# A change to a kernel

A Trainium2 kernel in raw Bass. Each change is traced through the code before it is run; then its result is given, and at the end why.

## The inputs

From the reference program:

~~~python
kernel_name = 'mk_flamingo_gated_d1_seqx_r2_279a30'
~~~

The reference program's inputs, by name, type and shape:

~~~text
x: float32 [8, 512, 512]
ctx_1024: float32 [8, 512, 512]
mask_SxS2_bk1: bool [512, 512]
g_xattn: float32 [1]
g_ffn: float32 [1]
L0_xattn_q_w: float32 [512, 512]
L0_xattn_q_b: float32 [512]
L0_xattn_k_w: float32 [512, 512]
L0_xattn_k_b: float32 [512]
L0_xattn_v_w: float32 [512, 512]
L0_xattn_v_b: float32 [512]
L0_xattn_o_w: float32 [512, 512]
L0_xattn_o_b: float32 [512]
L0_ffn_W_r: float32 [512, 512]
L0_ffn_W_k: float32 [512, 512]
L0_ffn_W_v: float32 [512, 512]
L0_ffn_mu_r: float32 [512]
L0_ffn_mu_k: float32 [512]
~~~

## The kernel

This version passes the check below.

~~~python
from contextlib import ExitStack
import concourse.bass as bass
from concourse import mybir
F32 = mybir.dt.float32
F32R = mybir.dt.float32r
BF16 = mybir.dt.bfloat16
U8 = mybir.dt.uint8
I32 = mybir.dt.int32
ALU = mybir.AluOpType
ACT = mybir.ActivationFunctionType
P = 128
B, S, D = 8, 512, 512
NH, HD = 16, 32
CH = D // P
TT = S // P
GH = P // HD
GROUPS = NH // GH
TILES = GH * TT
EPS = 1e-5
SCALE = 1.0 / float(HD) ** 0.5
MASKED = 2.0 ** 100
RSQRT_MAGIC = float(0x5F3759DF)
NEWTON = 3
PARTS = 3
END = TILES + 1
def parts(kind, n, first, steps=(0, 1, 2)):
    return {first + at: [(kind, n, part)] for part, at in enumerate(steps)}
PE_SIDE = [
    parts("Q", 1, 0) | parts("K", 1, 3) | parts("V", 2, 9, (0, 3, 7)),
    parts("Q", 2, 0) | parts("K", 2, 3) | parts("V", 3, 9, (0, 3, 7)),
    parts("Q", 3, 0) | parts("K", 3, 3) | {s: [("T", n, 0)] for n, s in enumerate((6, 8, 9, 10, 12, 13, 14, 16))},
    parts("Q", 4, 0) | parts("K", 4, 3) | parts("V", 0, 6) | parts("V", 1, 10, (0, 2, 6)),
]
OUT_SIDE = [
    {3: [("Q", 1)], 6: [("K", 1)], END: [("V", 2)]},
    {2: [("R", 0)], 3: [("Q", 2)], 6: [("K", 2)], END: [("V", 3)]},
    {2: [("R", 1)], 3: [("Q", 3)], 6: [("K", 3)]}
    | {s + 1: [("T", n)] for n, s in enumerate((6, 8, 9, 10, 12, 13, 14, 16))},
    {2: [("R", 2)], 3: [("Q", 4)], 6: [("K", 4)], 9: [("V", 0)], END: [("V", 1), ("R", 3)]},
]
PROLOGUE = [("T", n) for n in range(8)] + [("Q", 0), ("K", 0), ("V", 0), ("V", 1)]
NEXT_BATCH = [("T", n) for n in range(8)] + [("Q", 4), ("K", 4), ("V", 0), ("V", 1)]
ORDER = [item for c in range(GROUPS) for item in
         [i[:2] for step in range(END) for i in PE_SIDE[c].get(step, []) if i[2] == 0] + [("R", c)]]
ORDER_LAST = [item for item in ORDER if item not in NEXT_BATCH]
SIDE_BANKS = 3
SIDE_PER_BATCH = len(ORDER)
HI_PER_BATCH, HI_PROLOGUE = (len([i for i in items if i[0] != "V"]) for items in (ORDER, PROLOGUE))
assert SIDE_PER_BATCH % SIDE_BANKS == 0
SM_RING, P_RING, S_BANKS = 4, 4, 2
HEAD = 1
DMA_HEAD = 16
STACK_DMAS = 6
UNIT = 256
UM = UNIT // P
def build(nc, x, ctx_in, mask, g_xattn, g_ffn, wq, bq, wk, bk, wv, bv, wo, bo, wr, wkk, wvv, mur, muk, ident_d, out, ctx_dram):
    keep = ExitStack()
    stage1 = ExitStack()
    stage2 = ExitStack()
    def sem(name):
        return keep.enter_context(nc.semaphore(name))
    def sb(stack, name, shape, dt=F32):
        return stack.enter_context(nc.sbuf_tensor(name, shape, dt))
    with keep:
        banks = [keep.enter_context(nc.psum_tensor(f"bank{i}", [P, 512], F32)) for i in range(8)]
        ident = sb(keep, "ident", [P, P])
        gates = sb(keep, "gates", [P, 2])
        tg = sb(keep, "tg", [P, 2])
        bq_col = sb(keep, "bq_col", [P, CH])
        bq_neg = sb(keep, "bq_neg", [P, CH])
        bk_col = sb(keep, "bk_col", [P, CH])
        mur_col = sb(keep, "mur_col", [P, CH])
        muk_col = sb(keep, "muk_col", [P, CH])
        bv_row = sb(keep, "bv_row", [P, D])
        tgbo = sb(keep, "tgbo", [P, D])
        w1_hi = [sb(stage1, f"w{n}_hi", [P, CH, D], F32R) for n in "qkv"]
        w1_lo = [sb(stage1, f"w{n}_lo", [P, CH, D], F32R) for n in "qkv"]
        act_hi = [sb(stage1, f"{n}T_hi", [P, CH, S], F32R) for n in ("x", "c")]
        act_lo = [sb(stage1, f"{n}T_lo", [P, CH, S], F32R) for n in ("x", "c")]
        nat = [sb(stage1, f"{n}_nat", [P, TT, D]) for n in ("x", "c")]
        qk_hi = [sb(stage1, f"{n}_hi", [P, S], F32R) for n in "qk"]
        qk_lo = [sb(stage1, f"{n}_lo", [P, S], F32R) for n in "qk"]
        stack = [[sb(stage1, f"{n}_stack{s}", [3 * HD, GH, S], F32R) for n in "qk"] for s in range(2)]
        v_sb = sb(stage1, "v_sb", [P, TT, D])
        pT = sb(stage1, "pT", [P, GH, TT, S])
        neg_s = sb(stage1, "neg_s", [P, SM_RING, S])
        probs = sb(stage1, "probs", [P, P_RING, S])
        mask_big = sb(stage1, "mask_big", [P, TT, S], BF16)
        negmax = sb(stage1, "negmax", [P, TILES])
        den = sb(stage1, "den", [P, 2, TILES])
        rden = sb(stage1, "rden", [P, TILES])
        rden_rep = sb(stage1, "rden_rep", [P, TT, GH, HD])
        ctx_sb = sb(stage1, "ctx_sb", [P, 2, S])
        stats = sb(stage1, "stats", [P, TT, 6])
        mv = sb(stage1, "mv", [P, TT, 2])
        var_eps = sb(stage1, "var_eps", [P, TT])
        newton = sb(stage1, "newton", [P, TT])
        rstd = sb(stage1, "rstd", [P, TT])
        mask_u8 = probs[:].rearrange("p r k -> p (r k)").bitcast(U8)[:, 0:TT * S].rearrange("p (t k) -> p t k", t=TT)
        stage1.close()
        w2_hi = [sb(stage2, f"w2{n}_hi", [P, CH, D], F32R) for n in "okrv"]
        w2_lo = [sb(stage2, f"w2{n}_lo", [P, CH, D], F32R) for n in "okrv"]
        w2_raw = sb(stage2, "w2_raw", [P, 2, CH, D])
        c_raw = sb(stage2, "c_raw", [P, 2, CH, UNIT])
        x_in = sb(stage2, "x_in", [P, 2, UM, D])
        x1 = sb(stage2, "x1", [P, 2, UM, D])
        o_sb = sb(stage2, "o_sb", [P, 2, UM, D])
        c_hi = sb(stage2, "c_hi", [P, CH, UNIT], F32R)
        c_lo = sb(stage2, "c_lo", [P, CH, UNIT], F32R)
        xh = sb(stage2, "xh", [P, UM, D])
        xT = sb(stage2, "xT", [P, 2, CH, 1 + UNIT])
        diff = sb(stage2, "diff", [P, CH, UNIT])
        mix = [sb(stage2, f"mix_{n}", [P, CH, UNIT]) for n in "kr"]
        mix_hi = [sb(stage2, f"mix_{n}_hi", [P, CH, UNIT], F32R) for n in "kr"]
        mix_lo = [sb(stage2, f"mix_{n}_lo", [P, CH, UNIT], F32R) for n in "kr"]
        relu = sb(stage2, "relu", [P, UM, D])
        kact = sb(stage2, "kact", [P, UM, D])
        kact_hi = sb(stage2, "kact_hi", [P, CH, UNIT], F32R)
        kact_lo = sb(stage2, "kact_lo", [P, CH, UNIT], F32R)
        recept = sb(stage2, "recept", [P, UM, D])
        stats2 = sb(stage2, "stats2", [P, UM, 6])
        mv2 = sb(stage2, "mv2", [P, UM, 2])
        var_eps2 = sb(stage2, "var_eps2", [P, UM])
        newton2 = sb(stage2, "newton2", [P, UM])
        rstd2 = sb(stage2, "rstd2", [P, UM])
        stage2.close()
        s_bank, pt_bank, pv_bank, side_bank = banks[0:2], banks[2:4], banks[4], banks[5:8]
        k_bank, r_bank, v_bank, o_bank = banks[0:2], banks[2:4], banks[4:6], banks[6:8]
        small_ld = sem("small_ld")
        unused = sem("unused")
        ident_ld = sem("ident_ld")
        mask_ld = sem("mask_ld")
        w_ld = [sem(f"w_ld{n}") for n in range(3)]
        consts = sem("consts")
        mask_done = sem("mask_done")
        w_hi_done, w_lo_done = sem("w_hi_done"), sem("w_lo_done")
        x_ld, c_ld = sem("x_ld"), sem("c_ld")
        bn_done, mv_done, pool_chain, xhat_done = sem("bn_done"), sem("mv_done"), sem("pool_chain"), sem("xhat_done")
        side_mm, side_hi, side_done = sem("side_mm"), sem("side_hi"), sem("side_done")
        stacked = [sem(f"stacked_head{j}") for j in range(GH)]
        s_mm, s_min, p_exp, p_tr = sem("s_mm"), sem("s_min"), sem("p_exp"), sem("p_tr")
        pt_out = [sem("pt_out_dve"), sem("pt_out_act")]
        rden_calc, rden_ready = sem("rden_calc"), sem("rden_ready")
        ctx_st = [sem("ctx_st0"), sem("ctx_st1")]
        w2_ld = [sem("w2_ld0"), sem("w2_ld1")]
        w2_hi_done, w2_lo_done = sem("w2_hi_done"), sem("w2_lo_done")
        c2_ld, x2_ld = [sem("c2_ld0"), sem("c2_ld1")], [sem("x2_ld0"), sem("x2_ld1")]
        c2_hi, c2_lo, xb_done = sem("c2_hi"), sem("c2_lo"), sem("xb_done")
        o_mm, x1_done, bn2_done, mv2_done = sem("o_mm"), sem("x1_done"), sem("bn2_done"), sem("mv2_done")
        pool_chain2, xh_done, t_mm, xT_done, carry_done = (
            sem("pool_chain2"), sem("xh_done"), sem("t_mm"), sem("xT_done"), sem("carry_done"))
        diff_done, mix_done, mixhi_done, mixlo_done = sem("diff_done"), [sem("mixk"), sem("mixr")], [
            sem("mixk_hi"), sem("mixr_hi")], [sem("mixk_lo"), sem("mixr_lo")]
        k_mm, r_mm, v_mm = sem("k_mm"), sem("r_mm"), sem("v_mm")
        relu_done, kact_done, kacthi_done, kactlo_done, recept_done = (
            sem("relu_done"), sem("kact_done"), sem("kacthi_done"), sem("kactlo_done"), sem("recept_done"))
        y_done, o_done = sem("y_done"), sem("o_done")
        out_st = [sem("out_st0"), sem("out_st1")]
        def side_no(b, item):
            if b is None:
                return PROLOGUE.index(item)
            order = ORDER_LAST if isinstance(b, int) and b == B - 1 else ORDER
            return b * SIDE_PER_BATCH + len(PROLOGUE) + order.index(item)
        def side_bank_of(b, item):
            if b is None:
                return side_bank[PROLOGUE.index(item) % SIDE_BANKS]
            order = ORDER_LAST if isinstance(b, int) and b == B - 1 else ORDER
            return side_bank[(len(PROLOGUE) + order.index(item)) % SIDE_BANKS]
        def hi_no(b, item):
            if b is None:
                return PROLOGUE.index(item)
            order = [i for i in (ORDER_LAST if isinstance(b, int) and b == B - 1 else ORDER) if i[0] != "V"]
            return b * HI_PER_BATCH + HI_PROLOGUE + order.index(item)
        def done(number):
            return number + 1 + SIDE_BANKS
        def listed(table, b, c, step):
            return [i for i in table[c].get(step, []) if not (is_last(b) and i[:2] in NEXT_BATCH)]
        def previous_r(b, c):
            return done(side_no(b, ("R", c - 1))) if c else b * SIDE_PER_BATCH + len(PROLOGUE) + SIDE_BANKS
        def is_last(b):
            return isinstance(b, int) and b == B - 1
        def tile_no(b, c, i):
            return b * (GROUPS * TILES) + (c * TILES + i)
        def where(c, i):
            c, i = c + i // TILES, i % TILES
            return c % 2, i // TT, i % TT
        def blocks(bank):
            return bank[:].rearrange("p (a t) -> p a t", a=TT)
        def apart(engine):
            engine.sem_inc(unused, 1)
        block = keep.enter_context(nc.Block())
        @block.sync
        def _(sp):
            def load_nat(b):
                sp.dma_start(nat[0][:], x[bass.ds(b * S, S), :].rearrange("(t p) c -> p t c", p=P)).then_inc(x_ld, 16)
                sp.dma_start(nat[1][:], ctx_in[bass.ds(b * S, S), :].rearrange("(t p) c -> p t c", p=P)).then_inc(c_ld, 16)
            def load_w(n, w):
                sp.dma_start(pT[:, n, :, :], w.rearrange("(a p) e -> p a e", p=P)).then_inc(w_ld[n], 16)
            load_w(0, wq)
            load_nat(0)
            load_w(1, wk)
            sp.dma_start(ident[:], ident_d).then_inc(ident_ld, 16)
            for t, a in ((bq_col, bq), (bk_col, bk), (mur_col, mur), (muk_col, muk)):
                sp.dma_start(t[:], a).then_inc(small_ld, 16)
            sp.dma_start(gates[:, 0:1], g_xattn.to_broadcast([P, 1])).then_inc(small_ld, 16)
            sp.dma_start(gates[:, 1:2], g_ffn.to_broadcast([P, 1])).then_inc(small_ld, 16)
            sp.dma_start(bv_row[:], bv.to_broadcast([P, D])).then_inc(small_ld, 16)
            sp.dma_start(tgbo[:], bo.to_broadcast([P, D])).then_inc(small_ld, 16)
            sp.dma_start(mask_u8, mask.rearrange("(t p) k -> p t k", p=P)).then_inc(mask_ld, 16)
            load_w(2, wv)
            def stack_rows(b, kind, n, bands, source, heads=range(GH)):
                dst = stack[n % 2]["QK".index(kind)]
                for j in heads:
                    for band in bands:
                        sp.dma_start(dst[HD * band:HD * (band + 1), j, :].bitcast(F32),
                                     source[HD * j:HD * (j + 1), :].bitcast(F32)).then_inc(stacked[j], 16)
            def stack_group(b, kind, n):
                if kind == "Q":
                    sp.wait_ge(side_hi, hi_no(b, (kind, n)) + 1)
                    apart(sp)
                    stack_rows(b, kind, n, (0, 1), qk_hi[0])
                sp.wait_ge(side_done, done(side_no(b, (kind, n))))
                apart(sp)
                if kind == "Q":
                    stack_rows(b, kind, n, (2,), qk_lo[0])
                else:
                    for j in range(GH):
                        stack_rows(b, kind, n, (0, 2), qk_hi[1], (j,))
                        stack_rows(b, kind, n, (1,), qk_lo[1], (j,))
            stack_group(None, "Q", 0)
            stack_group(None, "K", 0)
            def batch(b):
                for c in range(GROUPS):
                    for step in range(END + 1):
                        for kind, n in listed(OUT_SIDE, b, c, step):
                            if kind == "Q":
                                sp.wait_ge(s_mm, tile_no(b, c, 0) + HEAD)
                                apart(sp)
                            if kind in "QK":
                                stack_group(b, kind, n)
                            if kind == "R":
                                sp.wait_ge(side_done, done(side_no(b, (kind, n))))
                                apart(sp)
                                sp.dma_start(ctx_dram[bass.ds(b * D + n * P, P), :], ctx_sb[:, n % 2, :]).then_inc(
                                    ctx_st[n % 2], 16)
                    if c == 0 and not is_last(b):
                        sp.wait_ge(side_mm, b * SIDE_PER_BATCH + len(PROLOGUE))
                        apart(sp)
                        load_nat(b + 1)
                    if c == 2 and is_last(b):
                        sp.wait_ge(side_mm, side_no(b, ("K", 3)) + 1)
                        apart(sp)
                        for n, w in enumerate((wo, wkk, wr, wvv)):
                            if n >= 2:
                                sp.wait_ge(w2_lo_done, n - 1)
                            sp.dma_start(w2_raw[:, n % 2], w.rearrange("(a p) e -> p a e", p=P)).then_inc(w2_ld[n % 2], 16)
            with sp.Fori(0, B - 1) as b:
                batch(b)
            batch(B - 1)
            for s in range(2):
                sp.wait_ge(ctx_st[s], 16 * 2 * B + DMA_HEAD)
            def load_unit(b, h):
                sp.dma_start(c_raw[:, h], ctx_dram[bass.ds(b * D, D), :].rearrange("(a p) t -> p a t", p=P)[
                    :, :, h * UNIT:(h + 1) * UNIT]).then_inc(c2_ld[h], 16)
                sp.dma_start(x_in[:, h], x[bass.ds(b * S + h * UNIT, UNIT), :].rearrange(
                    "(m p) c -> p m c", p=P)).then_inc(x2_ld[h], 16)
            load_unit(0, 0)
            load_unit(0, 1)
            def step2(b, h):
                if not is_last(b):
                    sp.wait_ge(c2_lo, b * 2 + h + 1)
                    apart(sp)
                    sp.wait_ge(x1_done, (b * 2 + h + 1) * UM)
                    apart(sp)
                    load_unit(b + 1, h)
                sp.wait_ge(o_done, b * 2 + h + 1 + HEAD)
                apart(sp)
                sp.dma_start(out[bass.ds(b * S + h * UNIT, UNIT), :].rearrange("(m p) c -> p m c", p=P),
                             o_sb[:, h]).then_inc(out_st[h], 16)
            with sp.Fori(0, B - 1) as b:
                step2(b, 0)
                step2(b, 1)
            step2(B - 1, 0)
            step2(B - 1, 1)
            for s in range(2):
                sp.wait_ge(out_st[s], 16 * B + DMA_HEAD)
        @block.tensor
        def _(pe):
            def one_term(part, dst, w_hi, w_lo, r_hi, r_lo, lhs, rhs):
                left, right = ((w_hi, r_lo), (w_lo, r_hi), (w_hi, r_hi))[part]
                for a in range(CH):
                    mm = nc.tensor.matmul(dst, lhs(left, a), rhs(right, a), start=(part == 0 and a == 0),
                                          stop=(part == PARTS - 1 and a == CH - 1))
                return mm
            def three_terms(*operands):
                for part in range(PARTS):
                    mm = one_term(part, *operands)
                return mm
            def side(b, kind, n, part):
                item = (kind, n)
                bank = side_bank_of(b, item)
                if part == 0:
                    pe.wait_ge(side_done, side_no(b, item) + 1)
                if kind == "T":
                    of = 0 if b is None else b + 1
                    if n < TT:
                        pe.wait_ge(xhat_done, of * TT + n + 1)
                    else:
                        pe.wait_ge(c_ld, of * 16 + 16)
                    rows = nat[n // TT][:, n % TT, :]
                    for a in range(CH):
                        mm = nc.tensor.transpose(bank[:, a * P:(a + 1) * P], rows[:, a * P:(a + 1) * P], ident[:])
                if kind in "QK":
                    which = "QK".index(kind)
                    if n in (0, 4) and part == 0:
                        pe.wait_ge(side_done, done(side_no(b, ("T", TT * which + TT - 1))))
                    cols = slice((n % 4) * P, (n % 4 + 1) * P)
                    mm = one_term(part, bank[:], w1_hi[which], w1_lo[which], act_hi[which], act_lo[which],
                                  lambda w, a: w[:, a, cols], lambda r, a: r[:, a, :])
                if kind == "V":
                    share = 2 * PARTS * CH // PARTS
                    for at in range(part * share, (part + 1) * share):
                        k, term, a = at // (PARTS * CH), at // CH % PARTS, at % CH
                        keys = 2 * (n % 2) + k
                        left, right = ((act_hi[1], w1_lo[2]), (act_lo[1], w1_hi[2]), (act_hi[1], w1_hi[2]))[term]
                        mm = nc.tensor.matmul(bank[:, k * UNIT:(k + 1) * UNIT], left[:, a, keys * P:(keys + 1) * P],
                                              right[:, a, n // 2 * UNIT:(n // 2 + 1) * UNIT],
                                              start=(term == 0 and a == 0), stop=(term == PARTS - 1 and a == CH - 1))
                if kind == "R":
                    pe.wait_ge(rden_ready, b * GROUPS + n + 1 + HEAD)
                    for q in range(TT):
                        mm = nc.tensor.transpose(bank[:, q * P:(q + 1) * P],
                                                 rden_rep[:, q].rearrange("p j d -> p (j d)"), ident[:])
                if kind in "TR" or part == PARTS - 1:
                    mm.then_inc(side_mm, 1)
            def scores(b, c, i):
                slot, j, q = where(c, i)
                if i % TT == 0:
                    pe.wait_ge(stacked[j], (b * GROUPS + c + i // TILES + 1) * STACK_DMAS * 16)
                pe.wait_ge(s_min, tile_no(b, c, i) + 1)
                nc.tensor.matmul(s_bank[i % S_BANKS][:], stack[slot][0][:, j, q * P:(q + 1) * P],
                                 stack[slot][1][:, j, :], start=True, stop=True).then_inc(s_mm, 1)
            def transpose_probs(b, c, i):
                pe.wait_ge(p_exp, tile_no(b, c, i) + 1 + SM_RING)
                pe.wait_ge(pt_out[i % 2], b * (GROUPS * TILES // 2) + (c * TILES + i) // 2 + HEAD)
                for a in range(TT):
                    mm = nc.tensor.transpose(pt_bank[i % 2][:, a * P:(a + 1) * P],
                                             probs[:, i % P_RING, a * P:(a + 1) * P], ident[:])
                mm.then_inc(p_tr, 1)
            def context(b, c):
                for s in range(2):
                    pe.wait_ge(pt_out[s], (b * GROUPS + c + 1) * (TILES // 2) + HEAD)
                pe.wait_ge(side_done, previous_r(b, c))
                for a in range(TT):
                    for j in range(GH):
                        head = c * GH + j
                        nc.tensor.matmul(pv_bank[j * HD:(j + 1) * HD, :], v_sb[:, a, head * HD:(head + 1) * HD],
                                         pT[:, j, a, :], start=(a == 0), stop=(a == TT - 1))
            pe.wait_ge(ident_ld, 16)
            for kind, n in PROLOGUE:
                if kind in "QK":
                    pe.wait_ge(w_lo_done, 1 + "QK".index(kind))
                if kind == "V":
                    pe.wait_ge(w_lo_done, 3)
                for part in range(1 if kind == "T" else PARTS):
                    side(None, kind, n, part)
            for i in range(2):
                scores(0, 0, i)
            def batch(b):
                for c in range(GROUPS):
                    for i in range(TILES):
                        if not (is_last(b) and c == GROUPS - 1 and i + 2 >= TILES):
                            scores(b, c, i + 2)
                        for kind, n, part in listed(PE_SIDE, b, c, i):
                            side(b, kind, n, part)
                        transpose_probs(b, c, i)
                    for kind, n, part in listed(PE_SIDE, b, c, TILES):
                        side(b, kind, n, part)
                    context(b, c)
                    side(b, "R", c, 0)
            with pe.Fori(0, B - 1) as b:
                batch(b)
            batch(B - 1)
            def o_proj(b, h):
                u = b * 2 + h
                pe.wait_ge(c2_lo, u + 1)
                pe.wait_ge(x1_done, u * UM)
                for m in range(UM):
                    three_terms(o_bank[m][:], c_hi, c_lo, w2_hi[0], w2_lo[0],
                                lambda w, a: w[:, a, m * P:(m + 1) * P], lambda r, a: r[:, a, :]).then_inc(o_mm, 1)
            def transposes(b, h):
                u = b * 2 + h
                pe.wait_ge(kact_done, u * UM + HEAD)
                for m in range(UM):
                    pe.wait_ge(xh_done, u * UM + m + 1)
                    for a in range(CH):
                        mm = nc.tensor.transpose(k_bank[m][:, a * P:(a + 1) * P], xh[:, m, a * P:(a + 1) * P], ident[:])
                    mm.then_inc(t_mm, 1)
            def k_proj(b, h):
                pe.wait_ge(mixlo_done[0], b * 2 + h + 1)
                for m in range(UM):
                    for half in range(2):
                        n = 2 * m + half
                        mm = three_terms(k_bank[m][:, half * UNIT:(half + 1) * UNIT], w2_hi[1], w2_lo[1],
                                         mix_hi[0], mix_lo[0], lambda w, a: w[:, a, n * P:(n + 1) * P],
                                         lambda r, a: r[:, a, :])
                    mm.then_inc(k_mm, 1)
            def r_proj(b, h):
                u = b * 2 + h
                pe.wait_ge(mixlo_done[1], u + 1)
                pe.wait_ge(recept_done, u * UM + HEAD)
                for m in range(UM):
                    three_terms(r_bank[m][:], mix_hi[1], mix_lo[1], w2_hi[2], w2_lo[2],
                                lambda w, a: w[:, a, m * P:(m + 1) * P], lambda r, a: r[:, a, :]).then_inc(r_mm, 1)
            def v_proj(b, h):
                u = b * 2 + h
                pe.wait_ge(kactlo_done, u + 1 + HEAD)
                pe.wait_ge(y_done, u * UM + HEAD)
                for m in range(UM):
                    three_terms(v_bank[m][:], kact_hi, kact_lo, w2_hi[3], w2_lo[3],
                                lambda w, a: w[:, a, m * P:(m + 1) * P], lambda r, a: r[:, a, :]).then_inc(v_mm, 1)
            pe.wait_ge(w2_lo_done, 4)
            o_proj(0, 0)
            o_proj(0, 1)
            transposes(0, 0)
            def step2(b, h):
                k_proj(b, h)
                r_proj(b, h)
                if h == 0:
                    transposes(b, 1)
                elif not is_last(b):
                    transposes(b + 1, 0)
                v_proj(b, h)
                if not is_last(b):
                    o_proj(b + 1, h)
            with pe.Fori(0, B - 1) as b:
                step2(b, 0)
                step2(b, 1)
            step2(B - 1, 0)
            step2(B - 1, 1)
        @block.scalar
        def _(act):
            act.wait_ge(small_ld, 16 * 8)
            nc.scalar.activation(tg[:], gates[:], ACT.Tanh).then_inc(consts, 1)
            nc.scalar.mul(bq_neg[:], bq_col[:], -SCALE).then_inc(consts, 1)
            def split_w(n):
                act.wait_ge(w_ld[n], 16)
                nc.scalar.mul(w1_hi[n][:], pT[:, n], -SCALE if n == 0 else 1.0).then_inc(w_hi_done, 1)
            def side(b, kind, n):
                item = (kind, n)
                bank = side_bank_of(b, item)
                if kind == "V":
                    return
                if kind == "Q" and n:
                    for copied in stacked:
                        act.wait_ge(copied, (b * GROUPS + n) * STACK_DMAS * 16)
                if kind == "R":
                    act.wait_ge(ctx_st[n % 2], (b * 2 + n // 2) * 16 + DMA_HEAD)
                act.wait_ge(side_mm, side_no(b, item) + 1)
                if kind == "T":
                    t = n % TT
                    nc.scalar.copy(act_hi[n // TT][:, :, t * P:(t + 1) * P], blocks(bank)).then_inc(side_hi, 1)
                if kind in "QK":
                    which = "QK".index(kind)
                    bias = (bq_neg, bk_col)[which][:, n % 4:n % 4 + 1]
                    nc.scalar.activation(qk_hi[which][:], bank[:], ACT.Identity, bias=bias).then_inc(side_hi, 1)
                if kind == "R":
                    nc.scalar.copy(ctx_sb[:, n % 2, :], bank[:]).then_inc(side_hi, 1)
            def exp(b, c, i):
                if i == TILES:
                    act.wait_ge(rden_ready, b * GROUPS + c + HEAD)
                act.wait_ge(s_min, tile_no(b, c, i) + 1 + S_BANKS)
                act.wait_ge(p_tr, tile_no(b, c, i) + 1)
                g = (c + i // TILES) % 2
                k = i % TILES
                nc.scalar.activation(probs[:, i % P_RING, :], neg_s[:, i % SM_RING, :], ACT.Exp,
                                     bias=negmax[:, k:k + 1], scale=-1.0,
                                     accum_out=den[:, g, k:k + 1]).then_inc(p_exp, 1)
            def probs_out(b, c, i):
                _, j, q = where(c, i)
                act.wait_ge(p_tr, tile_no(b, c, i) + 1 + P_RING)
                nc.scalar.copy(pT[:, j, :, q * P:(q + 1) * P], blocks(pt_bank[i % 2])).then_inc(pt_out[1], 1)
            split_w(0)
            for kind, n in PROLOGUE:
                if (kind, n) == ("T", TT):
                    split_w(1)
                if (kind, n) == ("Q", 0):
                    split_w(2)
                side(None, kind, n)
            exp(0, 0, 0)
            def batch(b):
                for c in range(GROUPS):
                    for i in range(TILES):
                        if not (is_last(b) and c == GROUPS - 1 and i + 1 >= TILES):
                            exp(b, c, i + 1)
                        for kind, n in listed(OUT_SIDE, b, c, i):
                            side(b, kind, n)
                        if i % 2:
                            probs_out(b, c, i)
                        if is_last(b) and c == GROUPS - 1 and i in (2, 5, 8, 11):
                            n = (i - 2) // 3
                            act.wait_ge(w2_ld[n % 2], 16 * (n // 2 + 1))
                            nc.scalar.copy(w2_hi[n][:], w2_raw[:, n % 2]).then_inc(w2_hi_done, 1)
                    for kind, n in listed(OUT_SIDE, b, c, END):
                        side(b, kind, n)
            with act.Fori(0, B - 1) as b:
                batch(b)
            batch(B - 1)
            def context_hi(b, h):
                act.wait_ge(c2_ld[h], b * 16 + 16)
                act.wait_ge(o_mm, (b * 2 + h) * UM)
                nc.scalar.copy(c_hi[:], c_raw[:, h]).then_inc(c2_hi, 1)
            def xT_out(b, h):
                u = b * 2 + h
                if h == 1:
                    act.wait_ge(xT_done, u * UM)
                    nc.scalar.copy(xT[:, 1, :, 0:1], xT[:, 0, :, UNIT:UNIT + 1]).then_inc(carry_done, 1)
                for m in range(UM):
                    act.wait_ge(t_mm, u * UM + m + 1)
                    nc.scalar.copy(xT[:, h, :, 1 + m * P:1 + (m + 1) * P], blocks(k_bank[m])).then_inc(xT_done, 1)
            def mixed_hi(b, h, n):
                act.wait_ge(mix_done[n], (b * 2 + h + 1) * CH)
                nc.scalar.copy(mix_hi[n][:], mix[n][:]).then_inc(mixhi_done[n], 1)
            def step2(b, h):
                u = b * 2 + h
                for m in range(UM):
                    act.wait_ge(kact_done, u * UM + HEAD)
                    act.wait_ge(k_mm, u * UM + m + 1)
                    nc.scalar.activation(relu[:, m], k_bank[m][:], ACT.Relu).then_inc(relu_done, 1)
                act.wait_ge(kact_done, (u + 1) * UM + HEAD)
                nc.scalar.copy(kact_hi[:].rearrange("p a t -> p (a t)"),
                               kact[:].rearrange("p m d -> p (m d)")).then_inc(kacthi_done, 1)
                if not is_last(b):
                    context_hi(b + 1, h)
                act.wait_ge(y_done, u * UM + HEAD)
                for m in range(UM):
                    act.wait_ge(r_mm, u * UM + m + 1)
                    nc.scalar.activation(recept[:, m], r_bank[m][:], ACT.Sigmoid).then_inc(recept_done, 1)
                if not (h and is_last(b)):
                    nb, nh = (b, 1) if h == 0 else (b + 1, 0)
                    xT_out(nb, nh)
                    mixed_hi(nb, nh, 0)
                    mixed_hi(nb, nh, 1)
            context_hi(0, 0)
            context_hi(0, 1)
            xT_out(0, 0)
            mixed_hi(0, 0, 0)
            mixed_hi(0, 0, 1)
            with act.Fori(0, B - 1) as b:
                step2(b, 0)
                step2(b, 1)
            step2(B - 1, 0)
            step2(B - 1, 1)
        @block.vector
        def _(dve):
            def split_w(n):
                dve.wait_ge(w_hi_done, n + 1)
                nc.vector.scalar_tensor_tensor(out=w1_lo[n][:], in0=pT[:, n], scalar=-SCALE if n == 0 else 1.0,
                                               in1=w1_hi[n][:], op0=ALU.mult, op1=ALU.subtract).then_inc(w_lo_done, 1)
            def layer_stats(b):
                dve.wait_ge(x_ld, b * 16 + 16)
                dve.wait_ge(mv_done, b * TT)
                dve.wait_ge(xhat_done, b * TT)
                for t in range(TT):
                    nc.vector.bn_stats(stats[:, t, :], nat[0][:, t, :]).then_inc(bn_done, 1)
                for t in range(TT):
                    dve.wait_ge(bn_done, b * TT + t + 1)
                    apart(dve)
                    nc.vector.bn_aggr(mv[:, t, :], stats[:, t, :]).then_inc(mv_done, 1)
            def side(b, kind, n):
                item = (kind, n)
                bank = side_bank_of(b, item)
                if kind == "V":
                    dve.wait_ge(side_mm, side_no(b, item) + 1)
                    cols = slice(n // 2 * UNIT, (n // 2 + 1) * UNIT)
                    nc.vector.tensor_tensor(v_sb[:, 2 * (n % 2):2 * (n % 2) + 2, cols],
                                            bank[:].rearrange("p (k e) -> p k e", k=2),
                                            bv_row[:, None, cols].to_broadcast([P, 2, UNIT]), ALU.add).then_inc(side_done, 1)
                    return
                dve.wait_ge(side_hi, hi_no(b, item) + 1)
                if kind == "T":
                    w, t = n // TT, slice(n % TT * P, (n % TT + 1) * P)
                    nc.vector.tensor_tensor(act_lo[w][:, :, t], blocks(bank), act_hi[w][:, :, t],
                                            ALU.subtract).then_inc(side_done, 1)
                if kind in "QK":
                    which = "QK".index(kind)
                    bias = (bq_neg, bk_col)[which][:, n % 4:n % 4 + 1]
                    nc.vector.scalar_tensor_tensor(out=qk_lo[which][:], in0=bank[:], scalar=bias, in1=qk_hi[which][:],
                                                   op0=ALU.add, op1=ALU.subtract).then_inc(side_done, 1)
                if kind == "R":
                    nc.vector.tensor_tensor(ctx_sb[:, n % 2, :], pv_bank[:], ctx_sb[:, n % 2, :],
                                            ALU.mult).then_inc(side_done, 1)
            def mask_and_min(b, c, i):
                _, _, q = where(c, i)
                k = i % TILES
                dve.wait_ge(s_mm, tile_no(b, c, i) + 1 + HEAD)
                dve.wait_ge(p_exp, tile_no(b, c, i) + 1)
                apart(dve)
                nc.vector.tensor_tensor_reduce(neg_s[:, i % SM_RING, :], s_bank[i % S_BANKS][:], mask_big[:, q, :], 1.0,
                                               3e38, ALU.add, ALU.min, negmax[:, k:k + 1]).then_inc(s_min, 1)
            def probs_out(b, c, i):
                _, j, q = where(c, i)
                dve.wait_ge(p_tr, tile_no(b, c, i) + 1 + P_RING)
                nc.vector.tensor_copy(pT[:, j, :, q * P:(q + 1) * P], blocks(pt_bank[i % 2])).then_inc(pt_out[0], 1)
            def reciprocals(b, c):
                g = b * GROUPS + c
                dve.wait_ge(p_exp, (g + 1) * TILES + SM_RING)
                dve.wait_ge(rden_ready, g + HEAD)
                nc.vector.reciprocal(rden[:], den[:, c % 2, :]).then_inc(rden_calc, 1)
                dve.wait_ge(rden_calc, g + 1)
                src = rden[:].rearrange("p (j q) -> p q j", j=GH)[:, :, :, None].to_broadcast([P, TT, GH, HD])
                nc.vector.tensor_copy(rden_rep[:], src).then_inc(rden_ready, 1)
            layer_stats(0)
            dve.wait_ge(consts, 2)
            nc.vector.tensor_scalar(tgbo[:], tgbo[:], tg[:, 0:1], None, ALU.mult).then_inc(consts, 1)
            split_w(0)
            for kind, n in PROLOGUE:
                if (kind, n) == ("T", TT):
                    split_w(1)
                if (kind, n) == ("V", 0):
                    dve.wait_ge(mask_ld, 16)
                    nc.vector.tensor_scalar(mask_big[:], mask_u8, MASKED, None, ALU.mult).then_inc(mask_done, 1)
                    split_w(2)
                side(None, kind, n)
            dve.wait_ge(mask_done, 1)
            for i in range(2):
                mask_and_min(0, 0, i)
            def batch(b):
                for c in range(GROUPS):
                    for i in range(TILES):
                        if not (is_last(b) and c == GROUPS - 1 and i + 2 >= TILES):
                            mask_and_min(b, c, i + 2)
                        for kind, n in listed(OUT_SIDE, b, c, i):
                            side(b, kind, n)
                        if i % 2 == 0:
                            probs_out(b, c, i)
                        if c == 1 and i == 8 and not is_last(b):
                            layer_stats(b + 1)
                        if is_last(b) and c == GROUPS - 1 and i in (2, 5, 8, 11):
                            n = (i - 2) // 3
                            dve.wait_ge(w2_hi_done, n + 1)
                            nc.vector.tensor_tensor(w2_lo[n][:], w2_raw[:, n % 2], w2_hi[n][:],
                                                    ALU.subtract).then_inc(w2_lo_done, 1)
                    reciprocals(b, c)
                    for kind, n in listed(OUT_SIDE, b, c, END):
                        side(b, kind, n)
            with dve.Fori(0, B - 1) as b:
                batch(b)
            batch(B - 1)
            def context_lo(b, h):
                dve.wait_ge(c2_hi, b * 2 + h + 1)
                nc.vector.tensor_tensor(c_lo[:], c_raw[:, h], c_hi[:], ALU.subtract).then_inc(c2_lo, 1)
            def residual1(b, h):
                u = b * 2 + h
                dve.wait_ge(xb_done, u + 1)
                if not (isinstance(b, int) and b == 0):
                    dve.wait_ge(o_done, u - 1 + HEAD)
                for m in range(UM):
                    dve.wait_ge(o_mm, u * UM + m + 1)
                    nc.vector.scalar_tensor_tensor(out=x1[:, h, m], in0=o_bank[m][:], scalar=tg[:, 0:1],
                                                   in1=x_in[:, h, m], op0=ALU.mult, op1=ALU.add).then_inc(x1_done, 1)
                dve.wait_ge(mv2_done, u * UM)
                dve.wait_ge(xh_done, u * UM)
                for m in range(UM):
                    dve.wait_ge(x1_done, u * UM + m + 1)
                    nc.vector.bn_stats(stats2[:, m, :], x1[:, h, m]).then_inc(bn2_done, 1)
                for m in range(UM):
                    dve.wait_ge(bn2_done, u * UM + m + 1)
                    apart(dve)
                    nc.vector.bn_aggr(mv2[:, m, :], stats2[:, m, :]).then_inc(mv2_done, 1)
            def mixes(b, h):
                u = b * 2 + h
                dve.wait_ge(xT_done, (u + 1) * UM)
                if h == 1:
                    dve.wait_ge(carry_done, b + 1)
                dve.wait_ge(mix_done[1], u * CH)
                nc.vector.tensor_tensor(diff[:], xT[:, h, :, 1:1 + UNIT], xT[:, h, :, 0:UNIT],
                                        ALU.subtract).then_inc(diff_done, 1)
                dve.wait_ge(diff_done, u + 1)
                for n, mu in ((0, muk_col), (1, mur_col)):
                    dve.wait_ge(mixlo_done[n], u)
                    for a in range(CH):
                        nc.vector.scalar_tensor_tensor(out=mix[n][:, a], in0=diff[:, a], scalar=mu[:, a:a + 1],
                                                       in1=xT[:, h, a, 0:UNIT], op0=ALU.mult,
                                                       op1=ALU.add).then_inc(mix_done[n], 1)
                mixed_lo(b, h, 0)
            def mixed_lo(b, h, n):
                dve.wait_ge(mixhi_done[n], b * 2 + h + 1)
                nc.vector.tensor_tensor(mix_lo[n][:], mix[n][:], mix_hi[n][:], ALU.subtract).then_inc(mixlo_done[n], 1)
            def step2(b, h):
                u = b * 2 + h
                more = not (h and is_last(b))
                nb, nh = (b, 1) if h == 0 else (b + 1, 0)
                if more:
                    residual1(nb, nh)
                mixed_lo(b, h, 1)
                dve.wait_ge(kactlo_done, u + HEAD)
                for m in range(UM):
                    dve.wait_ge(relu_done, u * UM + m + 1)
                    nc.vector.scalar_tensor_tensor(out=kact[:, m], in0=k_bank[m][:], scalar=0.0, in1=relu[:, m],
                                                   op0=ALU.max, op1=ALU.mult).then_inc(kact_done, 1)
                dve.wait_ge(kacthi_done, u + 1)
                nc.vector.tensor_tensor(kact_lo[:].rearrange("p a t -> p (a t)"), kact[:].rearrange("p m d -> p (m d)"),
                                        kact_hi[:].rearrange("p a t -> p (a t)"), ALU.subtract).then_inc(kactlo_done, 1)
                if not is_last(b):
                    context_lo(b + 1, h)
                if more:
                    mixes(nb, nh)
                dve.wait_ge(out_st[h], b * 16 + DMA_HEAD)
                for m in range(UM):
                    dve.wait_ge(v_mm, u * UM + m + 1)
                    dve.wait_ge(recept_done, u * UM + m + 1 + HEAD)
                    nc.vector.scalar_tensor_tensor(out=o_sb[:, h, m], in0=v_bank[m][:], scalar=tg[:, 1:2],
                                                   in1=recept[:, m], op0=ALU.mult, op1=ALU.mult).then_inc(y_done, 1)
            dve.wait_ge(c2_ld[0], 16)
            nc.vector.memset(xT[:, 0, :, 0:1], 0.0).then_inc(mask_done, 1)
            dve.wait_ge(mask_done, 2)
            context_lo(0, 0)
            dve.wait_ge(consts, 3)
            dve.wait_ge(o_mm, UM)
            context_lo(0, 1)
            residual1(0, 0)
            mixes(0, 0)
            with dve.Fori(0, B - 1) as b:
                step2(b, 0)
                step2(b, 1)
            step2(B - 1, 0)
            step2(B - 1, 1)
        @block.gpsimd
        def _(pool):
            for ring, length in ((side_done, SIDE_BANKS), (s_min, S_BANKS), (p_exp, SM_RING), (p_tr, P_RING)):
                pool.sem_inc(ring, length)
            for signal in (s_mm, *pt_out, rden_ready, kact_done, y_done, recept_done, kactlo_done, o_done):
                pool.sem_inc(signal, HEAD)
            for signal in (*ctx_st, *out_st):
                pool.sem_inc(signal, DMA_HEAD)
            CHAIN = 3 + 4 * NEWTON
            def inverse_root(base, sem_, var, ve, y, t):
                n = [0]
                def link(ins):
                    n[0] += 1
                    ins.then_inc(sem_, 1)
                    pool.wait_ge(sem_, base + n[0])
                    apart(pool)
                link(nc.gpsimd.tensor_scalar(ve, var, EPS, None, ALU.add))
                link(nc.gpsimd.tensor_scalar(t.bitcast(I32), ve.bitcast(I32), -0.5, RSQRT_MAGIC, ALU.mult, ALU.add))
                link(nc.gpsimd.tensor_copy(y, t))
                for _ in range(NEWTON):
                    link(nc.gpsimd.tensor_tensor(t, y, y, ALU.mult))
                    link(nc.gpsimd.tensor_tensor(t, t, ve, ALU.mult))
                    link(nc.gpsimd.tensor_scalar(t, t, -0.5, 1.5, ALU.mult, ALU.add))
                    link(nc.gpsimd.tensor_tensor(y, y, t, ALU.mult))
            def normalise(b):
                pool.wait_ge(mv_done, (b + 1) * TT)
                apart(pool)
                inverse_root(b * CHAIN, pool_chain, mv[:, :, 1], var_eps[:], rstd[:], newton[:])
                for t in range(TT):
                    nc.gpsimd.tensor_scalar(nat[0][:, t, :], nat[0][:, t, :], mv[:, t, 0:1], rstd[:, t:t + 1],
                                            ALU.subtract, ALU.mult).then_inc(xhat_done, 1)
            normalise(0)
            with pool.Fori(0, B - 1) as b:
                normalise(b + 1)
            def add_bias(b, h):
                pool.wait_ge(x2_ld[h], b * 16 + 16)
                nc.gpsimd.tensor_tensor(x_in[:, h], x_in[:, h], tgbo[:, None, :].to_broadcast([P, UM, D]),
                                        ALU.add).then_inc(xb_done, 1)
            def normalise2(b, h):
                u = b * 2 + h
                pool.wait_ge(mv2_done, (u + 1) * UM)
                apart(pool)
                inverse_root(u * CHAIN, pool_chain2, mv2[:, :, 1], var_eps2[:], rstd2[:], newton2[:])
                pool.wait_ge(t_mm, u * UM)
                apart(pool)
                for m in range(UM):
                    nc.gpsimd.tensor_scalar(xh[:, m], x1[:, h, m], mv2[:, m, 0:1], rstd2[:, m:m + 1],
                                            ALU.subtract, ALU.mult).then_inc(xh_done, 1)
            def step2(b, h):
                u = b * 2 + h
                if not (h and is_last(b)):
                    normalise2(*((b, 1) if h == 0 else (b + 1, 0)))
                if not is_last(b):
                    add_bias(b + 1, h)
                pool.wait_ge(y_done, (u + 1) * UM + HEAD)
                nc.gpsimd.tensor_tensor(o_sb[:, h], o_sb[:, h], x1[:, h], ALU.add).then_inc(o_done, 1)
            pool.wait_ge(consts, 3)
            add_bias(0, 0)
            add_bias(0, 1)
            normalise2(0, 0)
            with pool.Fori(0, B - 1) as b:
                step2(b, 0)
                step2(b, 1)
            step2(B - 1, 0)
            step2(B - 1, 1)
def kernel(x, ctx_1024, mask_SxS2_bk1, g_xattn, g_ffn, L0_xattn_q_w, L0_xattn_q_b, L0_xattn_k_w, L0_xattn_k_b,
           L0_xattn_v_w, L0_xattn_v_b, L0_xattn_o_w, L0_xattn_o_b, L0_ffn_W_r, L0_ffn_W_k, L0_ffn_W_v, L0_ffn_mu_r,
           L0_ffn_mu_k):
    import numpy as np
    import concourse.bacc as bacc
    from concourse.bass_utils import run_bass_kernel_spmd
    def turned(w):
        return np.ascontiguousarray(np.asarray(w).T)
    def columns(v):
        return np.ascontiguousarray(np.asarray(v).reshape(CH, P).T)
    def row(v):
        return np.asarray(v).reshape(1, -1)
    arrays = {
        "x": np.asarray(x).reshape(B * S, D),
        "ctx": np.asarray(ctx_1024).reshape(B * S, D),
        "mask": np.asarray(mask_SxS2_bk1),
        "g_xattn": row(g_xattn), "g_ffn": row(g_ffn),
        "wqT": turned(L0_xattn_q_w), "bq": columns(L0_xattn_q_b),
        "wkT": turned(L0_xattn_k_w), "bk": columns(L0_xattn_k_b),
        "wvT": turned(L0_xattn_v_w), "bv": row(L0_xattn_v_b),
        "woT": turned(L0_xattn_o_w), "bo": row(L0_xattn_o_b),
        "wrT": turned(L0_ffn_W_r), "wkkT": turned(L0_ffn_W_k), "wvvT": turned(L0_ffn_W_v),
        "mur": columns(L0_ffn_mu_r), "muk": columns(L0_ffn_mu_k),
        "ident_d": np.eye(P, dtype=np.float32),
    }
    nc = bacc.Bacc("TRN2", target_bir_lowering=False, num_devices=1)
    args = [nc.dram_tensor(name, a.shape, mybir.dt.from_np(a.dtype), kind="ExternalInput").ap()
            for name, a in arrays.items()]
    out = nc.dram_tensor("out", (B * S, D), F32, kind="ExternalOutput").ap()
    ctx_dram = nc.dram_tensor("ctx_dram", (B * D, S), F32, kind="Internal").ap()
    build(nc, *args, out, ctx_dram)
    result = run_bass_kernel_spmd(nc, [arrays], core_ids=[0])
    return result.results[0]["out"].reshape(B, S, D)
~~~

## The check

Each version is built for the chip and then run in the instruction-level simulator with its race detector on. The run must end, and the outputs must be finite and agree with the reference within bounds. A version can fail by a data race, a semaphore race, a deadlock, NaN or inf, wrong values, a read of memory that it has not written, or a refusal by the build. The simulator fills memory that was never written with NaN and refuses most reads of bytes that still belong to an earlier tile.

## Change 1, to the kernel above

~~~diff
--- before.py
+++ after.py
@@ -22,22 +22,22 @@
 RSQRT_MAGIC = float(0x5F3759DF)
 NEWTON = 3
 PARTS = 3
+R_STEP = 2
 END = TILES + 1
-def parts(kind, n, first, steps=(0, 1, 2)):
-    return {first + at: [(kind, n, part)] for part, at in enumerate(steps)}
+def parts(kind, n, *steps):
+    return {step: [(kind, n, part)] for part, step in enumerate(steps)}
+T_STEPS = (5, 7, 9, 10, 11, 12, 13, 14)
 PE_SIDE = [
-    parts("Q", 1, 0) | parts("K", 1, 3) | parts("V", 2, 9, (0, 3, 7)),
-    parts("Q", 2, 0) | parts("K", 2, 3) | parts("V", 3, 9, (0, 3, 7)),
-    parts("Q", 3, 0) | parts("K", 3, 3) | {s: [("T", n, 0)] for n, s in enumerate((6, 8, 9, 10, 12, 13, 14, 16))},
-    parts("Q", 4, 0) | parts("K", 4, 3) | parts("V", 0, 6) | parts("V", 1, 10, (0, 2, 6)),
+    parts("Q", 1, 0, 1, 2) | parts("K", 1, 4, 6, 8) | parts("V", 2, 10, 12, 14),
+    parts("Q", 2, 0, 1, 2) | parts("K", 2, 4, 6, 8) | parts("V", 3, 10, 12, 14),
+    parts("Q", 3, 0, 1, 2) | parts("K", 3, 4, 6, 8) | {step: [("T", n, 0)] for n, step in enumerate(T_STEPS)},
+    parts("Q", 4, 0, 1, 2) | parts("K", 4, 4, 5, 6) | parts("V", 0, 8, 9, 10) | parts("V", 1, 12, 13, 14),
 ]
-OUT_SIDE = [
-    {3: [("Q", 1)], 6: [("K", 1)], END: [("V", 2)]},
-    {2: [("R", 0)], 3: [("Q", 2)], 6: [("K", 2)], END: [("V", 3)]},
-    {2: [("R", 1)], 3: [("Q", 3)], 6: [("K", 3)]}
-    | {s + 1: [("T", n)] for n, s in enumerate((6, 8, 9, 10, 12, 13, 14, 16))},
-    {2: [("R", 2)], 3: [("Q", 4)], 6: [("K", 4)], 9: [("V", 0)], END: [("V", 1), ("R", 3)]},
-]
+OUT_SIDE = [{step + 1: [item[:2] for item in items] for step, items in side.items()
+             if items[0][0] == "T" or items[0][2] == PARTS - 1} for side in PE_SIDE]
+for c in range(GROUPS - 1):
+    OUT_SIDE[c + 1].setdefault(R_STEP, []).insert(0, ("R", c))
+OUT_SIDE[-1][END] = [("R", GROUPS - 1)]
 PROLOGUE = [("T", n) for n in range(8)] + [("Q", 0), ("K", 0), ("V", 0), ("V", 1)]
 NEXT_BATCH = [("T", n) for n in range(8)] + [("Q", 4), ("K", 4), ("V", 0), ("V", 1)]
 ORDER = [item for c in range(GROUPS) for item in
~~~

### Trace

1. The hunks.
 - `R_STEP = 2` is added.
 - `parts` now takes absolute steps instead of an offset and relative steps.
 - `T_STEPS` replaces (6,8,9,10,12,13,14,16) by (5,7,9,10,11,12,13,14).
 - `PE_SIDE` moves parts: K to 4,6,8 (4,5,6 in group 3), V 2 and V 3 to 10,12,14, V 0 to 8,9,10, V 1 to 12,13,14.
 - `OUT_SIDE` is now derived: each item is evacuated one step after its last part, with R(c-1) at step 2 of the next group and R(3) at END.
 - Touched, among others: side banks 5 to 7, `side_mm`, `side_hi`, `side_done`, `stacked`, `qk_hi/lo`, `v_sb`, `act_hi/lo`, `pv_bank`, `ctx_sb`.

2. Names and build. TILES = 16, END = 17, GROUPS = 4. The comprehension keeps a step if `items[0][0] == "T"` or the part equals 2.
 - Group 0: Q1 part 2 at 2 gives 3; K1 part 2 at 8 gives 9; V2 part 2 at 14 gives 15.
 - Group 1: Q2 at 3, K2 at 9, V3 at 15. Group 2: Q3 at 3, K3 at 9, T at 6,8,10,11,12,13,14,15.
 - Group 3: Q4 at 3, K4 at 7, V0 at 11, V1 at 15.
 - `for c in range(GROUPS - 1)` sets key 2 to [("R", c)] in groups 1 to 3. END gets R3.
 Do PE dict keys collide under `|`? Group 2 has 0,1,2,4,6,8 against 5,7,9,10,...,14, so no collision. Group 3 has 0,1,2,4,5,6,8,9,10,12,13,14. No part is lost.

3. `ORDER` collects part-0 items over `range(END)`, then R.
 - Group 0: Q1, K1, V2, R0.
 - Group 1: Q2, K2, V3, R1.
 - Group 2: Q3 (0), K3 (4), T0 (5), T1 (7), T2 (9), ..., T7 (14), R2.
 - Group 3: Q4, K4, V0 (8), V1 (12), R3.
 The count is 4+4+11+5 = 24, divisible by 3. The order within group 2 is as before: K3 begins before T0.

4. Does the PE finish items in ORDER order? `side_mm` is incremented on the last part, while `side_no` assumes part-0 order. In group 2 K3 runs at 4, 6, 8, T0 at 5, and T1 at 7. T0 increments `side_mm` at step 5 and T1 at step 7, both before K3's last part at step 8. So the count K3 expects is met by T0.
 With base 12+b·24, the numbers are Q1 0, K1 1, V2 2, R0 3, Q2 4, K2 5, V3 6, R1 7, Q3 8, K3 9, T0 10, T1 11. K3's consumer waits `side_mm >= base+10`, which T0's increment meets. In the old table K3 was at 3, 4, 5 and T0 at 6, so order and completion agreed.

5. What does ACT do then? `side` waits `act.wait_ge(side_mm, side_no(b, item) + 1)`. OUT_SIDE of group 2 in step order is: R1 at 2, Q3 at 3, T0 at 6, T1 at 8, K3 at 9, T2 at 10. So the evacuation order is T0, T1, K3, while ORDER says K3, T0, T1. The counts and the order disagree for ACT, DVE and SP.

6. Trace the values for batch b in group 2. After Q3, `side_mm` = base+9. PE step 4: K3 part 0 waits `side_done >= side_no(K3)+1` = base+10. With the ring credit of 3, Q3's evacuation makes `side_done` base+9+3 = base+12, and R1's gives base+11, so this is met.
 PE step 5: T0 waits `side_done >= base+11`, met by R1 or Q3. Its transposes go to its bank and give `side_mm` = base+10. PE step 7: T1 waits `side_done >= base+12`, met once Q3 is evacuated; `side_mm` = base+11. PE step 8: K3 part 2 gives base+12. PE step 9: T2, number 12, waits `side_done >= base+13`, which needs one of T0, T1 or K3 evacuated.

7. ACT at step 6, T0: it waits `side_mm >= side_no(T0)+1` = base+11. That is met by T1's increment at PE step 7, so T0 itself is long complete. ACT copies T0, incrementing `side_hi`. Can the PE reach step 7 while ACT waits at step 6?
 - ACT's loop at i = 6 runs `exp(b,c,7)` first, then the side item. It then stalls until PE step 7's side, which follows `scores(b,c,9)` and `transpose_probs(b,c,6)`.
 - `transpose_probs` of tile 6 needs `p_exp >= tile 6 + 1 + 4`, that is exp 0 to 6 done, and exp 7 is already issued.
 - It also waits on `pt_out[0]` for tile 4, which DVE copies at its i = 4.
 - `scores(9)` waits `s_min >= tile 9 + 1`; with credit 2 this means 8 mins done, through mask_and_min of tile 7, issued by DVE at i = 5.
 So the PE reaches T1 if its `side_done` wait is met, which Q3 does. ACT is released.

8. ACT at step 8, T1: it waits base+12, met by K3's last part at PE step 8. That needs `scores(10)`, hence min of tile 8, from DVE i = 6, before its side. DVE at i = 6 performs `mask_and_min(8)` and then side T0, waiting `side_hi >= hi_no(T0)+1`.
 In `hi_no` the non-V order is Q1, K1, R0, Q2, K2, R1, Q3, K3, T0, T1, so K3 is 7, T0 is 8 and T1 is 9. After Q3 the count is hbase+7, and ACT's T0 copy makes it hbase+8. DVE's T0 needs hbase+9, which only ACT's next copy, T1 at ACT step 8, provides.

9. Does that close a cycle? DVE is stuck at i = 6 after `mask_and_min(8)` and before `probs_out(6)`. To release it, ACT must copy T1 at its step 8, which needs `side_mm` base+12 from K3's last part at PE step 8.
 - PE step 7: `transpose_probs(7)` waits `pt_out[1]` for tile 5, from ACT i = 5, done; it also needs exp 7, done at ACT i = 6.
 - PE step 8: `scores(10)` waits `s_min >= tile 10 + 1`, that is 11 including credit 2, so 9 mins (tiles 0 to 8). Tile 8 is issued before the stall, so it is met. It writes bank 0, whose tile 8 has been read. K3 part 2 follows and gives base+12.
 - ACT at i = 6 after T0: `probs_out` only for odd i. At i = 7: `exp(8)` needs `s_min` through tile 8 (`+1+S_BANKS`), met, and `p_tr >= tile 8 + 1` with credit 4, so transposes through tile 4, met. Then `probs_out(7)` needs `p_tr` through tile 7, which PE step 7 gives.
 - ACT i = 8: `exp(9)` waits `s_min >= tile 9 + 1 + 2`, so the min of tile 9. DVE issues `mask_and_min(9)` at i = 7, after its stuck i = 6 side.
 So ACT waits on DVE's min 9, DVE waits on ACT's T1 copy, which follows `exp(9)` in ACT's queue. The cycle is closed.

10. Check that no other increment breaks it. `side_hi` is incremented only by ACT. At DVE's wait it stands at hbase+8: Q3's copy was the seventh of the batch and T0's the eighth. V does not count. The baseline agrees, since in the old table K3 (copied at 6) preceded T0 (7). `hi_no` for Q3 is index 6, needing 7, consistent with seven copies. `s_min` is incremented only by DVE's min and the initial credit. Engine queues for ACT and DVE are strict FIFO in the Trainium skill's TensorE page, so neither overtakes its blocked wait.

11. Could the stale data produce an earlier fault? Groups 0 and 1 finish in order: K1 ends at 8, V2 starts at 10. V2 evacuated at 15 in group 0 precedes `context(b,0)`, which reads heads 0 to 3, columns 0 to 127; V2 fills columns 256 to 511, not used until group 2. R(c-1) at step 2 keeps its place before Q at 3.
 SP stacking of Q3 waits `side_hi` hbase+7 and `side_done` base+12, both satisfied by Q3. K3 on SP comes at step 9, with `side_done` base+13 met by any next evacuation, but DVE never makes one. T0's ACT copy overwrites `act_hi[0]` tokens while K3 reads `act_hi[1]`; Q3's reads ended, so no conflict arises there. Group 2 of batch 0 thus reaches the stall before any misordered read.

12. Does this depend on schedule? Each wait of the cycle counts, beyond the initial credit, increments from one engine in a fixed queue order, so the stop is the same on every timing. It occurs in the first `Fori` trip, b = 0. The last batch drops T items, so it would not show this alone. The forecast is a hang in group 2 of the first batch: DVE holds at T0 on `side_hi`, ACT holds at `exp(9)` on `s_min`, and the PE and SP follow. The mismatch of step 4 could also be reported as a semaphore ordering fault, but each of these semaphores has one incrementing engine after the credits, so the deadlock ranks first.

Verdict before the run: it deadlocks (chance of passing: 3 in 100).

### Result

The version deadlocked.

~~~text
DeadlockException: Deadlock detected!
simulate(): machine quiescent with 16 timeline(s) still parked — deadlock:
  Core 0: DVE waits for ACT, ACT waits for DVE.
  The program has branches, so an instruction said to be still to come may never run.
  Core 0: DVE is stuck at I-4686 (TensorTensor, kernel.py:583): side_hi (Sem118) is 18 and must be >= 19. ACT I-3295 (Activation, kernel.py:466) adds 1 on each pass of its loop, and ACT is stuck in that loop at I-3575; 29 more instructions would add to it.
  Core 0: ACT is stuck at I-3575 (EventSemaphore, just before kernel.py:476): s_min (Sem125) is 43 and must be >= 44. DVE I-6152 (ISA, kernel.py:599) adds 1 on each pass of its loop, and DVE is stuck in that loop at I-4686; 125 more instructions would add to it.
  Core 0: PL is stuck at I-5656 (EventSemaphore, just before kernel.py:7
~~~

## Trying a fix

Steps 4, 5, 8 and 9 found it. DVE at T0 needs side_hi 19 = 10 + 8 + 1 and sees 18; ACT at exp(9) needs s_min 44 = 41 + 3 and sees 43. ORDER must number by last part, as OUT_SIDE evacuates; this keeps every new step.

~~~diff
--- before.py
+++ after.py
@@ -42,5 +42,6 @@
 NEXT_BATCH = [("T", n) for n in range(8)] + [("Q", 4), ("K", 4), ("V", 0), ("V", 1)]
 ORDER = [item for c in range(GROUPS) for item in
-         [i[:2] for step in range(END) for i in PE_SIDE[c].get(step, []) if i[2] == 0] + [("R", c)]]
+         [i[:2] for step in range(END) for i in PE_SIDE[c].get(step, [])
+          if i[2] == (0 if i[0] == "T" else PARTS - 1)] + [("R", c)]]
 ORDER_LAST = [item for item in ORDER if item not in NEXT_BATCH]
 SIDE_BANKS = 3
~~~

Group 2 becomes Q3, T0, T1, K3, T2 to T7, matching completion, evacuation and the bank ring; the count stays 24. K3 moves to Q3's bank, so its first part at step 4 now waits for Q3's evacuation at step 3, which needs nothing later from the PE. T4 waits for K3's evacuation at step 9. A hidden fault elsewhere in the earlier V and T steps is the remaining risk, and looks small. Chance of passing: 91 in 100.

The patched version passed the check.

The run confirms that numbering by last part ends the stall, and none of the risks in the forecast appeared; the patched version was not run on a chip. The patch cures the fault and keeps every new step. It gives up one overlap: K3's first part used to need V3's evacuation and now needs Q3's. "ORDER must number by last part" is too strong: ending K3 before T0 in `PE_SIDE` and `T_STEPS` would also make the orders agree.

## Why change 1 failed

The rule comes from the code: `side_no` and `hi_no` turn a place in `ORDER` into a count, so `ORDER` has to follow the order in which items finish and are evacuated. Before the change, K3 ran at 3 to 5 and T started at 6, so first parts and last parts gave the same order.

The Trainium skill's TensorE page gives strict FIFO for ACT and DVE, so a chip would hang too (not run).

The trace in hindsight. The forecast of the trace was right. Steps 4, 5, 8 and 9 decided it, and they hold: the misnumbered items, then the two waits that close the cycle.

Step 11 is false in "V2 evacuated at 15 in group 0 precedes `context(b,0)`". DVE's last `probs_out` is at i = 14, before V2 at 15, and `context` waits for no V2 evacuation. The columns stated there, 0 to 127 against 256 to 511, still close that doubt.

The semaphore fault weighed in step 12 was not reported, and the patched version passed without it: as step 12 says, each of these semaphores has one incrementing engine after the credits.

To carry over. When a schedule table is re-timed and semaphore numbers come from the order of first parts, check that last parts and evacuations keep that order; for any inversion, follow the in-order queues of the engines that wait on each other.
